# Layer norm, causal latent attention, then a top-2 mixture of experts

A Trainium2 kernel in raw Bass, and a series of changes to it. Each change is traced through the code, then its result is given.

The projection phase normalises eight chunks of 512 tokens, forms q, k and v on the tensor engine, and stores q and k in DRAM as three bf16 parts each. The attention phase walks 16 groups of four heads: the sync engine loads stacked parts into a ring of four `q_st` and `k_st` tiles, the vector engine takes negated row maxima, and these return as extra rows of `q_st` against rows of ones in `k_st`. The scalar engine then exponentiates, GPSIMD masks the diagonal blocks, and the tensor engine multiplies by `v_aug`, whose lanes of ones yield the denominators. Later phases route tokens and run the experts with weights that the sync engine has loaded under `loaded`. Counted semaphores order all engines, and `Stacks` holds the buffers that live through both projection and attention.

## The inputs

The reference program's inputs, by name, type and shape:

~~~text
L0_attn_x: float32 [4, 1024, 256]
L0_attn_W_DKV: float32 [256, 64]
L0_attn_W_UK: float32 [64, 256]
L0_attn_W_UV: float32 [64, 256]
L0_attn_W_UQ: float32 [256, 256]
L0_attn_W_O: float32 [256, 256]
L0_ffn_Wr: float32 [256, 8]
L0_ffn_temp: float32 [1]
L0_ffn_W1: float32 [8, 256, 1024]
L0_ffn_b1: float32 [8, 1024]
L0_ffn_W2: float32 [8, 512, 256]
L0_ffn_b2: float32 [8, 256]
~~~

## The kernel

This version passes the check below. Parts that the changes do not touch are left out, as marked.

~~~python
from contextlib import ExitStack
import concourse.bass as bass
from concourse import mybir
F32 = mybir.dt.float32
BF16 = mybir.dt.bfloat16
I32 = mybir.dt.int32
ALU = mybir.AluOpType
ACT = mybir.ActivationFunctionType
AX = mybir.AxisListType
P = 128
BATCH, SEQ, D = 4, 1024, 256
NTOK = BATCH * SEQ
DC = D // P
LAT = 64
HEADS, HD = 16, 16
QUAD = 4
NQUAD = BATCH * HEADS // QUAD
CHUNK = 512
NCHUNK = NTOK // CHUNK
TPC = CHUNK // P
QT = SEQ // P
EPS = 1e-5
SCALE = HD ** -0.5
EXPERTS, TOP, FF = 8, 2, 512
FC = FF // P
FC_EARLY = 3
PARTS = 3
RUNS = [(0, 0, 3), (3 * HD, 0, 2), (5 * HD, 0, 1)]
STACK = 6 * HD
MAXROWS = STACK + PARTS
MASKED = -3.0e38
def project_phase(nc, block, life, dram, stacks, x, w_dkv, w_uk, w_uv, w_uq):
    with ExitStack() as ctx:
        def sb(name, shape, dt=F32):
            return ctx.enter_context(nc.sbuf_tensor(name, shape, dt))
        def ps(name, shape, dt=F32):
            return ctx.enter_context(nc.psum_tensor(name, shape, dt))
        def sem(name):
            return life.enter_context(nc.semaphore(name))
# ... lines 40 to 73 left out
        mean_var_ok = sem("a_mean_var_ok")
        rstd_ok = sem("a_rstd_ok")
        xn_ok = sem("a_xn_ok")
        xT_ps_ok = sem("a_xT_ps_ok")
# ... lines 78 to 80 left out
        v_ps_ok = sem("a_v_ps_ok")
        v_ok = sem("a_v_ok")
        v_st = pair(sem, "a_v_st")
        qk_ps_ok = [sem(f"a_{qk}_ps_ok") for qk in "qk"]
# ... lines 85 to 95 left out
        def rounds(n, c):
            return n // 2 if isinstance(n, int) else (n - c) // 2
        @block.sync
        def _(sp):
            def load(n, c):
                sp.dma_start(x_in[c][:], x[bass.ds(n * CHUNK, CHUNK), :].rearrange(
                    "(t p) d -> p t d", p=P)).then_inc(x_ok[c], 16)
            def step(n):
                c = n % 2
                if n + 3 < NCHUNK:
                    sp.wait_ge(xn_ok, n + 2)
                    load(n + 3, 1 - c)
                sp.wait_ge(v_ok, n + 2)
                sp.dma_start(dram["v"][bass.ds(n * CHUNK, CHUNK), :].rearrange("(t p) d -> p t d", p=P),
                             v_out[c][:]).then_inc(v_st[c], 16)
                for s, to in enumerate((dram["q_parts"], dram["k_parts"])):
                    sp.wait_ge(part3_ok[s], n + 1)
                    sp.dma_start(to[:, :, :, bass.ds(n * CHUNK, CHUNK)].rearrange("c g q n -> q c g n"),
                                 part[s][c][:]).then_inc(part_out[s][c], 16)
# ... lines 115 to 127 left out
            for n in range(NCHUNK):
                step(n)
                if n == STACKS_AT:
                    stored(NCHUNK // BATCH)
                    for g in range(EARLY_STACKS):
                        stacks.load(sp, g)
            stored(NCHUNK)
        @block.gpsimd
        def _(pool):
            nc.gpsimd.memset(ident[:], 0.0).then_inc(ident0, 1)
            pool.wait_ge(ident0, 1)
            nc.gpsimd.affine_select(out=ident[:], in_=ident[:], compare_op=ALU.not_equal, fill=1.0, base=0,
                                    pattern=[[-1, P]], channel_multiplier=1).then_inc(ident_ok, 1)
            nc.gpsimd.memset(minus_half[:], -0.5).then_inc(ident0, 1)
            stacks.masks(pool)
            pool.wait_ge(ident0, 2)
            def inverse_root(n):
                pool.wait_ge(mean_var_ok, n + 1)
                nc.gpsimd.tensor_scalar(var_eps[:], mean_var[:, :, 1], EPS, None, ALU.add).then_inc(root_chain, 1)
                pool.wait_ge(root_chain, n * 5 + 1)
                nc.gpsimd.tensor_tensor(root[:], var_eps[:], minus_half[:], ALU.pow).then_inc(root_chain, 1)
                pool.wait_ge(root_chain, n * 5 + 2)
                nc.gpsimd.tensor_tensor(newton[:], root[:], root[:], ALU.mult).then_inc(root_chain, 1)
                pool.wait_ge(root_chain, n * 5 + 3)
                nc.gpsimd.tensor_tensor(newton[:], newton[:], var_eps[:], ALU.mult).then_inc(root_chain, 1)
                pool.wait_ge(root_chain, n * 5 + 4)
                nc.gpsimd.tensor_scalar(newton[:], newton[:], -0.5, 1.5, ALU.mult, ALU.add).then_inc(root_chain, 1)
                pool.wait_ge(root_chain, n * 5 + 5)
                nc.gpsimd.tensor_tensor(rstd[:], root[:], newton[:], ALU.mult).then_inc(rstd_ok, 1)
            inverse_root(0)
            pool.wait_ge(w_in, 64)
            for d in range(DC):
                for m in range(DC):
                    nc.gpsimd.tensor_copy(
                        wuq_rh[:, d, m * P:(m + 1) * P].rearrange("p (r h) -> p r h", r=HD),
                        wuq[:, d, m * P:(m + 1) * P].rearrange("p (h r) -> p r h", r=HD)).then_inc(w_order_ok, 1)
            for m in range(DC):
                nc.gpsimd.tensor_copy(wuk_rh[:, m * P:(m + 1) * P].rearrange("p (r h) -> p r h", r=HD),
                                      wuk[:, m * P:(m + 1) * P].rearrange("p (h r) -> p r h", r=HD)).then_inc(
                    w_order_ok, 1)
            inverse_root(1)
            def step(n, c, left):
                if left >= 2:
                    inverse_root(n + 2)
                for s in range(2):
                    pool.wait_ge(part2_ok[s], n + 1)
                    nc.gpsimd.tensor_tensor(part[s][c][:, :, (2, 0)[s], :], rest[s][c][:], part[s][c][:, :, 1, :],
                                            ALU.subtract).then_inc(part3_ok[s], 1)
            for n in range(NCHUNK):
                step(n, n % 2, NCHUNK - 1 - n)
        @block.scalar
        def _(act):
            def turned(n, c):
                act.wait_ge(xT_ps_ok, n + 1)
                nc.scalar.activation(xnT[c][:].rearrange("p c n -> p (c n)"), tv_ps[:], ACT.Copy).then_inc(xnT_ok, 1)
            def first(n, c, s):
                act.wait_ge(qk_ps_ok[s], n + 1)
                act.wait_ge(part_out[s][c], (rounds(n, c) + 1) * 16)
                nc.scalar.activation(part[s][c][:, :, (0, 2)[s], :], qk_ps[s][:], ACT.Copy).then_inc(part1_ok[s], 1)
            def second(n, c, s):
                act.wait_ge(rest_ok[s], n + 2)
                nc.scalar.activation(part[s][c][:, :, 1, :], rest[s][c][:], ACT.Copy).then_inc(part2_ok[s], 1)
            def leave_v(n, c):
                act.wait_ge(v_ps_ok, n + 1)
                act.wait_ge(v_st[c], (rounds(n, c) + 1) * 16)
                nc.scalar.activation(v_out[c][:].rearrange("p t d -> p (t d)"), tv_ps[:], ACT.Copy).then_inc(v_ok, 1)
            def step(n, c, left):
                first(n, c, 0)
                if left >= 1:
                    turned(n + 1, 1 - c)
                first(n, c, 1)
                second(n, c, 0)
                leave_v(n, c)
                second(n, c, 1)
            turned(0, 0)
            steps(act, step)
        @block.vector
        def _(dve):
# ... lines 206 to 219 left out
            def normalise(n, c):
                dve.wait_ge(rstd_ok, n + 1)
                for t in range(TPC):
                    last = nc.vector.tensor_scalar(xn[c][:, t, :], x_in[c][:, t, :], mean_var[:, t, 0:1],
# ... lines 224 to 229 left out
            def step(n, c, left):
                dve.wait_ge(ckv_ps_ok, n + 1)
                nc.vector.tensor_copy(ckvT[:], ckv_ps[0:LAT, :]).then_inc(ckvT_ok, 1)
                if left >= 1:
                    normalise(n + 1, 1 - c)
                if left >= 2:
                    statistics(n + 2, c)
                leave(n, c, 0)
                leave(n, c, 1)
# ... lines 239 to 242 left out
            for s in range(2):
                dve.sem_inc(rest_ok[s], 1)
            dve.sem_inc(v_ok, 1)
            statistics(0, 0)
            normalise(0, 0)
# ... lines 248 to 250 left out
        def _(pe):
            def turn(n, c):
                pe.wait_ge(xn_ok, n + 1)
                if not isinstance(n, int) or n >= 1:
                    pe.wait_ge(v_ok, n)
                for d in range(DC):
                    for t in range(TPC):
# ... lines 258 to 260 left out
            def step(n, c, left):
                pe.wait_ge(xnT_ok, n + 1)
                for d in range(DC):
                    last = nc.tensor.matmul(ckv_ps[0:LAT, :], wdkv[:, d, :], xnT[c][:, d, :], start=(d == 0),
                                            stop=(d == DC - 1))
                last.then_inc(ckv_ps_ok, 1)
                pe.wait_ge(rest_ok[0], n + 1)
                for m in range(DC):
                    for d in range(DC):
                        last = nc.tensor.matmul(qk_ps[0][:, m, :], wuq_rh[:, d, m * P:(m + 1) * P], xnT[c][:, d, :],
                                                start=(d == 0), stop=(d == DC - 1))
                last.then_inc(qk_ps_ok[0], 1)
                if left >= 1:
                    turn(n + 1, 1 - c)
                pe.wait_ge(ckvT_ok, n + 1)
                pe.wait_ge(rest_ok[1], n + 1)
                for m in range(DC):
                    last = nc.tensor.matmul(qk_ps[1][:, m, :], wuk_rh[:, m * P:(m + 1) * P], ckvT[:],
                                            start=True, stop=True)
                last.then_inc(qk_ps_ok[1], 1)
                if left >= 1:
                    pe.wait_ge(xnT_ok, n + 2)
                else:
                    pe.wait_ge(v_ok, n + 1)
                for t in range(TPC):
                    last = nc.tensor.matmul(tv_ps[:, t * D:(t + 1) * D], ckvT[:, t * P:(t + 1) * P], wuv[:],
                                            start=True, stop=True)
                last.then_inc(v_ps_ok, 1)
# ... lines 289 to 292 left out
            steps(pe, step)
        return rest_ok + [v_ok]
RING = 4
EARLY_STACKS = 2
STACKS_AT = 5
LOADS = 2 * len(RUNS)
HALF = 512
PER_HALF = HALF // P
UNITS = QT + PER_HALF
PROB_BLOCKS = [(0, 0), (1, 0), (2, 0), (3, 0), (0, 1), (1, 1), (2, 1), (3, 1), (4, 1), (5, 1), (6, 1), (7, 1)]
MAX_BLOCKS = [(1, 0), (2, 0), (3, 0), (4, 0), (0, 0), (5, 0), (4, 1), (6, 0), (5, 1), (6, 1), (7, 0), (7, 1)]
HALF_DONE = [max(u for u, (_, half) in enumerate(PROB_BLOCKS) if half == h) + 1 for h in range(2)]
class Stacks:
    def __init__(self, nc, life, ctx, dram):
        def sb(name, shape, dt=F32):
            return ctx.enter_context(nc.sbuf_tensor(name, shape, dt, side="right"))
        self.nc, self.dram = nc, dram
        self.ident = sb("b_ident", [P, P], BF16)
        self.mask_max = sb("b_mask_max", [P, HALF])
        self.q = [sb(f"b_q_st{w}", [P, QUAD, SEQ], BF16) for w in range(RING)]
        self.k = [sb(f"b_k_st{w}", [P, QUAD, SEQ], BF16) for w in range(RING)]
        self.v = [sb(f"b_v_in{w}", [P, QT, QUAD * HD]) for w in range(2)]
        self.const0 = life.enter_context(nc.semaphore("b_const0"))
        self.const_ok = life.enter_context(nc.semaphore("b_const_ok"))
        self.ok = [life.enter_context(nc.semaphore(f"b_stack_ok{w}")) for w in range(RING)]
        self.v_ok = [life.enter_context(nc.semaphore(f"b_v_in_ok{w}")) for w in range(2)]
    def load(self, sp, g):
        b, w = divmod(g, RING)
        c, first = divmod(w * QUAD, P // HD)
        for stack, parts, reverse in ((self.q[w], self.dram["q_parts"], False),
                                      (self.k[w], self.dram["k_parts"], True)):
            rows = parts[c].rearrange("g (r h) n -> (g r) h n", r=HD)
            for to, part, n in RUNS:
                start = (PARTS - n if reverse else part) * HD
                sp.dma_start(stack[to:to + n * HD, :, :],
                             rows[start:start + n * HD, first:first + QUAD, b * SEQ:(b + 1) * SEQ]).then_inc(
                    self.ok[w], 16)
        sp.dma_start(self.v[g % 2][:], self.dram["v"].rearrange("(b t p) d -> b p t d", b=BATCH, p=P)[
            b, :, :, w * QUAD * HD:(w + 1) * QUAD * HD]).then_inc(self.v_ok[g % 2], 16)
    def masks(self, pool):
        nc, ident, mask_max = self.nc, self.ident, self.mask_max
        for tile in (ident, mask_max):
            nc.gpsimd.memset(tile[:], 0.0).then_inc(self.const0, 1)
        pool.wait_ge(self.const0, 2)
        nc.gpsimd.affine_select(out=ident[:], in_=ident[:], compare_op=ALU.not_equal, fill=1.0, base=0,
                                pattern=[[-1, P]], channel_multiplier=1).then_inc(self.const_ok, 1)
        nc.gpsimd.affine_select(out=mask_max[:], in_=mask_max[:], compare_op=ALU.is_ge, fill=MASKED,
                                base=HALF - P, pattern=[[-1, HALF]], channel_multiplier=1).then_inc(self.const_ok, 1)
def prob_unit(u):
    j, half = PROB_BLOCKS[u]
    first = max(0, j * P - half * HALF)
    return j, half, first, HALF - first, j >= half * PER_HALF
def max_unit(u):
    i, half = MAX_BLOCKS[u]
    width = min(HALF, (i + 1) * P - half * HALF)
    return i, half, width, i < (half + 1) * PER_HALF
def block_at(k):
    return k // (2 * QUAD) * 2 + k % 2, k % (2 * QUAD) // 2
def index_of(unit, h):
    return unit // 2 * 2 * QUAD + 2 * h + unit % 2
def attention_phase(nc, block, life, dram, stacks, projected, w1, w1_sb, w2, w2_early, loaded):
    NM, NS = 4, 3
    NP = 16
    LEAD = UNITS + 4
    COMBINE_STEPS = 5
    TURN = 2
    TOTAL = NQUAD * UNITS
    LAG = 2
    PER_QUAD = UNITS * QUAD
    HT = QUAD * QT
    DIAGONALS = QUAD * QT
    def turned_at(unit):
        g, u = divmod(unit - TURN, UNITS)
        return g - 1 if u == 0 and 1 <= g <= NQUAD else None
    max_items = []
    for unit in range(TOTAL + TURN + 1):
        if turned_at(unit) is not None:
            max_items.append(("turn", turned_at(unit)))
        if unit < TOTAL:
            max_items += [("score", unit * QUAD + h) for h in range(QUAD)]
    place = {item: k for k, item in enumerate(max_items)}
    with ExitStack() as ctx:
        def sb(name, shape, dt=F32):
            return ctx.enter_context(nc.sbuf_tensor(name, shape, dt))
        def ps(name, shape, dt=F32):
            return ctx.enter_context(nc.psum_tensor(name, shape, dt))
        def sem(name):
            return life.enter_context(nc.semaphore(name))
        def several(make, n, name, *rest):
            return [make(f"{name}{p}", *rest) for p in range(n)]
        ident, mask_max, q_st, k_st, v_in = stacks.ident, stacks.mask_max, stacks.q, stacks.k, stacks.v
        const_ok, stack_ok, v_in_ok = stacks.const_ok, stacks.ok, stacks.v_ok
        v_aug = several(sb, 2, "b_v_aug", [P, QT, QUAD, HD, 2])
        prob = several(sb, NP, "b_prob", [P, HALF])
        neg_max = several(sb, 2, "b_neg_max", [P, 2, QUAD, QT])
        max_part = sb("b_max_part", [P, PARTS, HT], BF16)
        max_rest = sb("b_max_rest", [P, HT])
        max_rows = several(sb, 2, "b_max_rows", [PARTS * HT, P], BF16)
        ctx_out = several(sb, 2, "b_ctx_out", [P, SEQ])
        max_ps = several(ps, NM, "b_max_ps", [P, HALF])
        prob_ps = several(ps, NS, "b_prob_ps", [P, HALF])
        acc_ps = ps("b_acc_ps", [P, HALF])
        ones_ok = sem("b_ones_ok")
        v_aug_ok = sem("b_v_aug_ok")
        max_sc_ok = sem("b_max_sc_ok")
        max_done = sem("b_max_done")
        chain = sem("b_chain")
        max_part_ok = sem("b_max_part_ok")
        rows_ps_ok = sem("b_rows_ps_ok")
        rows_ok = sem("b_rows_ok")
        rows_in = several(sem, RING, "b_rows_in")
        prob_sc_ok = sem("b_prob_sc_ok")
        prob_ok = sem("b_prob_ok")
        causal_ok = sem("b_causal_ok")
        pv_ok = sem("b_pv_ok")
        acc_out = several(sem, 2, "b_acc_out")
        ctx_st = several(sem, 2, "b_ctx_st")
        def turned_ps(g):
            return max_ps[place["turn", g] % NM][0:PARTS * HT, 0:P // 2].bitcast(BF16)
        @block.sync
        def _(sp):
            def load(g):
                if g >= RING:
                    sp.wait_ge(prob_sc_ok, PER_QUAD * (g - RING + 1))
                if g >= 2:
                    sp.wait_ge(v_aug_ok, g - 1)
                stacks.load(sp, g)
            def store(g):
                sp.wait_ge(acc_out[1], g + 1)
                sp.dma_start(dram["ctx"][g], ctx_out[g % 2][:]).then_inc(ctx_st[g % 2], 16)
                sp.dma_start(dram["den"][g * QUAD:(g + 1) * QUAD, :],
                             ctx_out[g % 2][1:P:2 * HD, :]).then_inc(ctx_st[g % 2], 16)
            for g in range(NQUAD + 2):
                if EARLY_STACKS <= g + 1 < NQUAD:
                    load(g + 1)
                if g < EXPERTS:
                    sp.dma_start(w1_sb[:, g, :, :], w1[g].rearrange("(c p) n -> p c n", p=P)).then_inc(loaded, 16)
                elif g < EXPERTS + FC_EARLY:
                    f = g - EXPERTS
                    sp.dma_start(w2_early[f][:], w2.rearrange("e (f p) n -> f p e n", p=P)[f]).then_inc(loaded, 16)
                if 0 <= g - 1 < NQUAD:
                    w = (g - 1) % RING
                    sp.wait_ge(rows_ok, g)
                    for n in range(PARTS):
                        sp.dma_start(q_st[w][STACK + n:STACK + n + 1, :, :].rearrange("o h (t n) -> o (h t) n", n=P),
                                     max_rows[(g - 1) % 2][n * HT:(n + 1) * HT, :]).then_inc(rows_in[w], 16)
                if g >= 2:
                    store(g - 2)
            for p in range(2):
                sp.wait_ge(ctx_st[p], 32 * (NQUAD // 2))
        @block.gpsimd
        def _(pool):
            for n, tile in enumerate(v_aug + k_st):
                nc.gpsimd.memset(tile[:] if n < 2 else tile[STACK:P, :, :], 1.0).then_inc(ones_ok, 1)
                pool.wait_ge(ones_ok, n + 1)
            def v_copy(g):
                pool.wait_ge(v_in_ok[g % 2], 16 * (g // 2 + 1))
                if g >= 2:
                    pool.wait_ge(pv_ok, UNITS * (g - 1))
                nc.gpsimd.tensor_copy(v_aug[g % 2][:, :, :, :, 0], v_in[g % 2][:].rearrange(
                    "p t (h r) -> p t h r", h=QUAD)).then_inc(v_aug_ok, 1)
            v_copy(0)
            for unit in range(TOTAL):
                g, u = divmod(unit, UNITS)
                if u == PER_HALF and g + 1 < NQUAD:
                    v_copy(g + 1)
                for n in range(unit * QUAD, (unit + 1) * QUAD):
                    if prob_unit(block_at(n)[0] % UNITS)[4]:
                        pool.wait_ge(prob_ok, n + 1)
                        nc.gpsimd.affine_select(out=prob[n % NP][:, 0:P], in_=prob[n % NP][:, 0:P],
                                                compare_op=ALU.is_ge, fill=0.0, base=0, pattern=[[1, P]],
                                                channel_multiplier=-1).then_inc(causal_ok, 1)
        @block.vector
        def _(dve):
            def combine(g, step):
                halves = neg_max[g % 2]
                both = halves[:, 0, :, PER_HALF:QT]
                whole = halves[:, 0, :, :].rearrange("p h t -> p (h t)")
                if step == 0:
                    dve.wait_ge(max_done, (g + 1) * PER_QUAD)
                    nc.vector.tensor_tensor(both, both, halves[:, 1, :, PER_HALF:QT], ALU.min).then_inc(chain, 1)
                elif step == 1:
                    if g >= 1:
                        dve.wait_ge(rows_ps_ok, g)
                    dve.wait_ge(chain, 4 * g + 1)
                    nc.vector.tensor_copy(max_part[:, 0, :], whole).then_inc(chain, 1)
                elif step == 2:
                    dve.wait_ge(chain, 4 * g + 2)
                    nc.vector.tensor_tensor(max_rest[:], whole, max_part[:, 0, :], ALU.subtract).then_inc(chain, 1)
                elif step == 3:
                    dve.wait_ge(chain, 4 * g + 3)
                    nc.vector.tensor_copy(max_part[:, 1, :], max_rest[:]).then_inc(chain, 1)
                elif step == 4:
                    dve.wait_ge(chain, 4 * g + 4)
                    nc.vector.tensor_tensor(max_part[:, 2, :], max_rest[:], max_part[:, 1, :],
                                            ALU.subtract).then_inc(max_part_ok, 1)
            for unit in range(TOTAL):
                g = unit // UNITS
                for n in range(unit * QUAD, (unit + 1) * QUAD):
                    block, h = block_at(n)
                    i, half, width, diagonal = max_unit(block % UNITS)
# ... lines 494 to 496 left out
                    if diagonal:
                        nc.vector.tensor_tensor_reduce(scores, scores, mask_max[:, HALF - width:HALF],
                                                       -1.0, -MASKED, ALU.add, ALU.min, to).then_inc(max_done, 1)
                    else:
                        nc.vector.tensor_reduce(to, scores, AX.X, ALU.max, negate=True).then_inc(max_done, 1)
                    if g >= 1 and n - g * PER_QUAD < COMBINE_STEPS:
# ... lines 503 to 506 left out
        def _(act):
            def acc_copy(g, half):
                act.wait_ge(pv_ok, g * UNITS + HALF_DONE[half])
                if g >= 2 and half == 0:
                    act.wait_ge(ctx_st[g % 2], 32 * (g // 2))
                nc.scalar.activation(ctx_out[g % 2][:, half * HALF:(half + 1) * HALF], acc_ps[:],
                                     ACT.Copy).then_inc(acc_out[half], 1)
            def rows_copy(g):
                act.wait_ge(rows_ps_ok, g + 1)
                if g >= 2:
                    act.wait_ge(rows_in[(g - 2) % RING], 16 * PARTS * ((g - 2) // RING + 1))
                nc.scalar.activation(max_rows[g % 2][:], turned_ps(g), ACT.Copy).then_inc(rows_ok, 1)
            for unit in range(-LEAD, TOTAL):
                if turned_at(unit + LEAD) is not None:
                    rows_copy(turned_at(unit + LEAD))
                if unit < 0:
                    continue
                g, u = divmod(unit, UNITS)
                if u == LAG and g >= 1:
                    acc_copy(g - 1, 1)
                if u == HALF_DONE[0] + LAG:
                    acc_copy(g, 0)
                for n in range(unit * QUAD, (unit + 1) * QUAD):
                    width = prob_unit(block_at(n)[0] % UNITS)[3]
                    act.wait_ge(prob_sc_ok, n + 1)
                    if n >= NP:
                        act.wait_ge(pv_ok, block_at(n - NP)[0] + 1)
                    nc.scalar.activation(prob[n % NP][:, 0:width], prob_ps[n % NS][:, 0:width], ACT.Exp,
                                         scale=SCALE).then_inc(prob_ok, 1)
            acc_copy(NQUAD - 1, 1)
        @block.tensor
        def _(pe):
            def bank_free(item):
# ... lines 540 to 542 left out
                if kind == "score":
                    pe.wait_ge(max_done, n + 1)
                else:
                    pe.wait_ge(rows_ok, n + 1)
            def max_scores(n):
# ... lines 548 to 551 left out
                if u == 0 and h == 0:
                    pe.wait_ge(stack_ok[g % RING], 16 * LOADS * (g // RING + 1))
                bank_free(item)
                out = max_ps[place[item] % NM]
                nc.tensor.matmul(out[:, 0:width], q_st[g % RING][0:STACK, h, i * P:(i + 1) * P],
                                 k_st[g % RING][0:STACK, h, half * HALF:half * HALF + width],
                                 start=True, stop=True).then_inc(max_sc_ok, 1)
            def prob_scores(n):
# ... lines 560 to 562 left out
                if unit == 0 and h == 0:
                    pe.wait_ge(ones_ok, RING + 2)
                if u == 0 and h == 0:
                    pe.wait_ge(rows_in[g % RING], 16 * PARTS * (g // RING + 1))
                if n >= NS:
                    pe.wait_ge(prob_ok, n - NS + 1)
                q0 = half * HALF + first
                nc.tensor.matmul(prob_ps[n % NS][:, 0:width], k_st[g % RING][0:MAXROWS, h, j * P:(j + 1) * P],
                                 q_st[g % RING][0:MAXROWS, h, q0:q0 + width], start=True,
                                 stop=True).then_inc(prob_sc_ok, 1)
            def products(unit):
# ... lines 574 to 581 left out
                if diagonal:
                    cut = sum(prob_unit(block_at(n)[0])[4] for n in range(index_of(u, QUAD - 1) + 1))
                    pe.wait_ge(causal_ok, g * DIAGONALS + cut)
                else:
                    pe.wait_ge(prob_ok, index_of(unit, QUAD - 1) + 1)
                for h in range(QUAD):
                    mm = nc.tensor.matmul(acc_ps[32 * h:32 * h + 2 * HD, first:first + width],
                                          v_aug[g % 2][:, j, h, :, :].rearrange("p r s -> p (r s)"),
                                          prob[index_of(unit, h) % NP][:, 0:width],
                                          start=(j == 0), stop=(j == (PER_HALF if half == 0 else QT) - 1),
                                          tile_position=(0, 32 * h))
                mm.then_inc(pv_ok, 1)
            def max_rows_transposed(g):
                pe.wait_ge(max_part_ok, g + 1)
                bank_free(("turn", g))
                nc.tensor.transpose(turned_ps(g), max_part[:].rearrange("p a n -> p (a n)"), ident[:]).then_inc(
                    rows_ps_ok, 1)
            pe.wait_ge(const_ok, 2)
            for projection_read in projected:
                pe.wait_ge(projection_read, NCHUNK + 1)
            for unit in range(TOTAL + LEAD + LAG):
                if turned_at(unit) is not None:
                    max_rows_transposed(turned_at(unit))
                for n in range(unit * QUAD, (unit + 1) * QUAD):
                    if unit < TOTAL:
                        max_scores(n)
                    if 0 <= unit - LEAD < TOTAL:
                        prob_scores(n - LEAD * QUAD)
                if unit - LEAD - LAG >= 0:
                    products(unit - LEAD - LAG)
BT = SEQ // P
REGION = NTOK + P
ROW_W, ROW_ID, ROW = D, D + 1, D + 2
SLOT_TILES = (TOP * NTOK + EXPERTS * (P - 1)) // P
ROW_BUFS = 5
SLOT_UNROLL = 2 * ROW_BUFS
SLOT_LEAD = 2 + (SLOT_TILES - 2) % SLOT_UNROLL
SPARE = SLOT_TILES + 1 - TOP * NTOK // P
OUT_ROWS = NTOK + P
def mixed_phase(nc, dram, x, w_o, w_r, temp, b_dram, w2, w1_sb, w2_early, loaded, out):
    with ExitStack() as ctx:
        def sb(name, shape, dt=F32):
            return ctx.enter_context(nc.sbuf_tensor(name, shape, dt))
# ... lines 625 to 627 left out
        bias = [sb("m_b1", [P, EXPERTS, 2 * FF]), sb("m_b2", [P, EXPERTS, D])]
        w2_sb = w2_early + [sb(f"m_w2_{f}", [P, EXPERTS, D]) for f in range(FC_EARLY, FC)]
        weights = (w1_sb, w2_sb, bias, loaded)
        route_phase(nc, dram, x, w_o, w_r, temp, b_dram, w2, weights, ident, tile_expert, tile_row, out)
        expert_phase(nc, dram, weights, ident, tile_expert, tile_row, out)
def route_phase(nc, dram, x, w_o, w_r, temp, b_dram, w2, weights, ident, tile_expert, tile_row, out):
    _, w2_sb, bias, loaded = weights
    BIG = 3.0e38
    PAIRS = BT // 2
    SPREADS = DC * SEQ // CHUNK
    with ExitStack() as ctx:
        def sb(name, shape, dt=F32):
            return ctx.enter_context(nc.sbuf_tensor(name, shape, dt))
        def ps(name, shape, dt=F32):
            return ctx.enter_context(nc.psum_tensor(name, shape, dt))
        def sem(name):
            return ctx.enter_context(nc.semaphore(name))
# ... lines 645 to 684 left out
        before = sb("r_before", [P, P], BF16)
        ones = sb("r_ones", [P, P], BF16)
        ones_row = sb("r_ones_row", [P, EXPERTS * BT])
        running = sb("r_running", [P, EXPERTS, BT])
# ... lines 689 to 744 left out
        def _(sp):
            def load(b):
                if b:
                    sp.wait_ge(inv_den_ok, b)
                sp.dma_start(den_in[:], dram["den"][b * HEADS:(b + 1) * HEADS, :].rearrange(
                    "h (t n) -> (h t) n", n=P)).then_inc(den_in_ok, 16)
                if b:
                    sp.wait_ge(proj_ok, b * PAIRS)
                context = dram["ctx"].rearrange("g (q s) n -> s (g q) n", s=2)[0]
                sp.dma_start(heads[:], context[b * D:(b + 1) * D, :].rearrange("(c p) n -> p c n", p=P)).then_inc(
                    ctx_in_ok, 16)
                if b:
                    sp.wait_ge(x2_ok, b * PAIRS)
                if b == 0:
                    sp.dma_start(wo[:], w_o.rearrange("(c p) n -> p c n", p=P)).then_inc(small_in, 16)
                    sp.dma_start(wr[:], w_r.rearrange("(c p) n -> p c n", p=P)).then_inc(small_in, 16)
                    sp.dma_start(temp_in[:], temp.rearrange("(o n) -> o n", o=1).to_broadcast([P, 1])).then_inc(
                        small_in, 16)
                sp.dma_start(x_in[:], x[b * SEQ:(b + 1) * SEQ, :].rearrange("(t p) d -> p t d", p=P)).then_inc(
                    x_in_ok, 16)
            load(0)
            for b in range(BATCH):
                if b + 1 < BATCH:
                    load(b + 1)
                for f in range(FC_EARLY, FC) if b == 0 else ():
                    sp.dma_start(w2_sb[f][:], w2.rearrange("e (f p) n -> f p e n", p=P)[f]).then_inc(loaded, 16)
                for e in range(b * EXPERTS // BATCH, (b + 1) * EXPERTS // BATCH):
                    for n in range(2):
                        sp.dma_start(bias[n][:, e, :], b_dram[n][e:e + 1, :].to_broadcast(
                            [P, b_dram[n].shape[1]])).then_inc(loaded, 16)
                sp.wait_ge(x2_ok, (b + 1) * PAIRS)
                sp.dma_start(out[b * SEQ:(b + 1) * SEQ, :].rearrange("(t p) d -> p t d", p=P),
# ... lines 777 to 789 left out
        def _(pool):
# ... lines 791 to 793 left out
            nc.gpsimd.affine_select(out=spread[:].rearrange("p c t (h r) -> p c t h r", r=HD),
                                    in_=spread[:].rearrange("p c t (h r) -> p c t h r", r=HD),
                                    compare_op=ALU.not_equal, fill=1.0, base=0,
                                    pattern=[[-BT * per_chunk, DC], [-1, BT], [-BT, per_chunk], [0, HD]],
                                    channel_multiplier=1).then_inc(const_ok, 1)
            nc.gpsimd.memset(ident[:], 0.0).then_inc(zeroed, 1)
            nc.gpsimd.memset(before[:], 1.0).then_inc(zeroed, 1)
            nc.gpsimd.memset(pad_row[:], 0.0).then_inc(zeroed, 1)
            pool.wait_ge(zeroed, 4)
            nc.gpsimd.affine_select(out=ident[:], in_=ident[:], compare_op=ALU.not_equal, fill=1.0, base=0,
                                    pattern=[[-1, P]], channel_multiplier=1).then_inc(const_ok, 1)
            nc.gpsimd.affine_select(out=before[:], in_=before[:], compare_op=ALU.is_gt, fill=0.0, base=0,
                                    pattern=[[1, P]], channel_multiplier=-1).then_inc(const_ok, 1)
            for tile, pattern, base0, by in ((order, [[0, BT], [-1, EXPERTS]], EXPERTS, 0),
                                             (token_f, [[P, BT]], 0, 1),
                                             (tile_index, [[1, SLOT_TILES + 1]], 0, 0),
                                             (region, [[REGION, EXPERTS]], 0, 0)):
                nc.gpsimd.iota(tile[:], pattern, base=base0, channel_multiplier=by,
                               allow_small_or_imprecise_dtypes=True).then_inc(const_ok, 1)
            nc.gpsimd.iota(pad_row[:, ROW_ID:ROW].bitcast(I32), [[0, 1]], base=NTOK,
                           channel_multiplier=1).then_inc(pad_row_ok, 1)
# ... lines 815 to 833 left out
        def _(dve):
# ... lines 835 to 958 left out
            then(nc.vector.reciprocal(inv_temp[:], temp_in[:]))
            dve.wait_ge(const_ok, 7)
            for b in range(BATCH):
                if b + 1 < BATCH:
# ... lines 963 to 972 left out
        def _(act):
            def take_root(b):
                act.wait_ge(inv_var_ok, b + 1)
                nc.scalar.activation(root[:], inv_var[:], ACT.Sqrt).then_inc(root_ok, 1)
            take_root(0)
            for b in range(BATCH):
                for t in range(PAIRS):
                    act.wait_ge(xnT_ps_ok, b * PAIRS + t + 1)
                    nc.scalar.activation(xnT[t % 2][:].rearrange("p t c n -> p (t c n)"), xnT_ps[:],
                                         ACT.Copy).then_inc(xnT_ok, 1)
                if b + 1 < BATCH:
                    take_root(b + 1)
                act.wait_ge(gap_ok, b + 1)
                nc.scalar.activation(power[:], gap[:], ACT.Exp).then_inc(power_ok, 1)
                if b:
                    act.wait_ge(second_in_slot, 16 * BT * b)
                nc.scalar.activation(second_row[:, :, 0:D], first_row[b % 2][:, :, 0:D],
                                     ACT.Copy).then_inc(copy_ok, 1)
        @block.tensor
        def _(pe):
# ... lines 993 to 1032 left out
            def counts(b):
# ... lines 1034 to 1036 left out
                nc.tensor.matmul(router_ps[:, 2, :], ones[:], flat, start=True,
                                 stop=True).then_inc(counts_ok, 1)
            pe.wait_ge(const_ok, 1)
            for k in range(SPREADS):
                spread_out(0, k)
            pe.wait_ge(const_ok, 3)
            pe.wait_ge(small_in, 48)
            for t in range(PAIRS):
# ... lines 1045 to 1057 left out
def expert_phase(nc, dram, weights, ident, tile_expert, tile_row, out):
    with ExitStack() as ctx:
        def sb(name, shape, dt=F32):
            return ctx.enter_context(nc.sbuf_tensor(name, shape, dt))
        def ps(name, shape, dt=F32):
            return ctx.enter_context(nc.psum_tensor(name, shape, dt))
        def sem(name):
            return ctx.enter_context(nc.semaphore(name))
        U, B = SLOT_UNROLL, ROW_BUFS
        LOOPS = (SLOT_TILES - SLOT_LEAD) // U
# ... lines 1068 to 1113 left out
        def _(sp):
            def load(n, c):
                row = sp.value_load(tile_row[0:1, n:n + 1] if isinstance(n, int) else tile_row[0:1, bass.ds(n, 1)],
                                    min_val=0, max_val=EXPERTS * REGION + (SPARE - 1) * P)
                sp.dma_start(rows[c % B][:], dram["rows"][bass.ds(row, P), :]).then_inc(rows_ok[c % B], 16)
            for n in range(SLOT_LEAD + 1):
                if n >= B:
                    sp.wait_ge(y_ok, n + 1)
                load(n, n)
            with sp.Fori(0, LOOPS) as it:
                for c in range(SLOT_LEAD, SLOT_LEAD + U):
                    sp.wait_ge(y_ok, it * U + c + 2)
                    load(it * U + c + 1, c + 1)
        @block.gpsimd
        def _(pool):
            pool.sem_inc(landed, B)
            def add(n, c):
                pool.wait_ge(y_ok, n + 1 + B)
                pool.sem_inc(turn, 1)
                nc.gpsimd.indirect_dma_start(
                    out=out, out_offset=bass.IndirectOffsetOnAxis(ap=token[c % B][:], axis=0), in_=y[c % B][:],
                    in_offset=None, compute_op=ALU.add).then_inc(added, 16)
                pool.wait_ge(added, (n + 1) * 16)
                pool.sem_inc(landed, 1)
            for n in range(SLOT_LEAD):
                add(n, n)
            with pool.Fori(0, LOOPS) as it:
                for c in range(SLOT_LEAD, SLOT_LEAD + U):
                    add(it * U + c, c)
        @block.vector
        def _(dve):
            dve.sem_inc(y_ok, B)
            dve.wait_ge(loaded, 16 * (3 * EXPERTS + FC))
            def rows_turned(n, c):
                dve.wait_ge(rowsT_ps_ok, n + 1)
# ... lines 1149 to 1176 left out
            def step(n, c, value):
                if value is None or n + 1 < SLOT_TILES:
                    rows_turned(n + 1, c + 1)
                if value is None or n < SLOT_TILES:
                    gated(n, c)
                if value is None or n >= 2:
                    weighted(n - 2, c - 2)
# ... lines 1184 to 1186 left out
        def _(act):
            def silu(n, c):
                act.wait_ge(g_sum_ok, n + 1)
                nc.scalar.activation(gate[c % 2][:], g_sum[c % 2][:], ACT.Silu).then_inc(gate_ok, 1)
            def hidden_turned(n, c):
                act.wait_ge(hiddenT_ps_ok, n + 1)
                nc.scalar.activation(hiddenT[c % 2][:], hiddenT_ps[:], ACT.Copy).then_inc(hiddenT_ok, 1)
            def step(n, c, value):
                if value is None or n < SLOT_TILES:
                    silu(n, c)
                if value is None or 1 <= n <= SLOT_TILES:
                    hidden_turned(n - 1, c - 1)
            steps(act, step)
        @block.tensor
        def _(pe):
# ... lines 1202 to 1234 left out
            def step(n, c, value):
                if value is None or n + 1 < SLOT_TILES:
                    rows_turned(n + 1, c + 1)
                if value is None or n < SLOT_TILES:
                    up(n, c, expert_of(n))
                if value is None or n >= 2:
                    down(n - 2, c - 2, expert_of(n - 2))
                if value is None or 1 <= n <= SLOT_TILES:
                    hidden_turned(n - 1, c - 1)
            rows_turned(0, 0)
            pe.wait_ge(loaded, 16 * (3 * EXPERTS + FC))
            steps(pe, step)
def build(nc, x, w_dkv, w_uk, w_uv, w_uq, w_o, w_r, temp, w1, b1, w2, b2, out):
    dram = {
        "q_parts": nc.dram_tensor("q_parts", [DC, PARTS, P, NTOK], BF16).ap(),
        "k_parts": nc.dram_tensor("k_parts", [DC, PARTS, P, NTOK], BF16).ap(),
        "v": nc.dram_tensor("v_rows", [NTOK, D], F32).ap(),
        "ctx": nc.dram_tensor("ctx_cols", [NQUAD, P, SEQ], F32).ap(),
        "den": nc.dram_tensor("ctx_dens", [BATCH * HEADS, SEQ], F32).ap(),
        "rows": nc.dram_tensor("slot_rows", [EXPERTS * REGION + SPARE * P, ROW], F32).ap(),
    }
    x = x.rearrange("b t d -> (b t) d")
    with ExitStack() as ctx:
        with ExitStack() as life, ExitStack() as stack_room, nc.Block() as block:
            stacks = Stacks(nc, life, stack_room, dram)
            projected = project_phase(nc, block, life, dram, stacks, x, w_dkv, w_uk, w_uv, w_uq)
            w1_sb = ctx.enter_context(nc.sbuf_tensor("w1_sb", [P, EXPERTS, DC, 2 * FF], F32))
            w2_early = [ctx.enter_context(nc.sbuf_tensor(f"w2_sb{f}", [P, EXPERTS, D], F32))
                        for f in range(FC_EARLY)]
            loaded = ctx.enter_context(nc.semaphore("loaded"))
            attention_phase(nc, block, life, dram, stacks, projected, w1, w1_sb, w2, w2_early, loaded)
        mixed_phase(nc, dram, x, w_o, w_r, temp, (b1, b2), w2, w1_sb, w2_early, loaded, out)
_INS = ["L0_attn_x", "L0_attn_W_DKV", "L0_attn_W_UK", "L0_attn_W_UV", "L0_attn_W_UQ", "L0_attn_W_O", "L0_ffn_Wr",
        "L0_ffn_temp", "L0_ffn_W1", "L0_ffn_b1", "L0_ffn_W2", "L0_ffn_b2"]
def kernel(**inputs):
# ... lines 1270 to 1274 left out
    for name in _INS:
        a = _np.ascontiguousarray(inputs[name])
        arrays[f"in_{name}"] = a
        args.append(nc.dram_tensor(f"in_{name}", a.shape, mybir.dt.from_np(a.dtype), kind="ExternalInput").ap())
    args.append(nc.dram_tensor("out_dram", (OUT_ROWS, D), F32, kind="ExternalOutput").ap())
# ... lines 1280 to 1283 left out
~~~

## The check

Each version is built for the chip and then run in the instruction-level simulator with its race detector on. The run must end, and the outputs must be finite and agree with the reference within bounds. A version can fail by a data race (a PSUM bank conflict among them), a semaphore race, a deadlock, NaN or inf, wrong values, a read of memory that it has not written, or a refusal by the build. The simulator fills memory that was never written with NaN and refuses most reads of bytes that still belong to an earlier tile.

## Change 1, to the kernel above

~~~diff
--- before.py
+++ after.py
@@ -169,6 +169,7 @@
             def step(n, c, left):
                 if left >= 2:
                     inverse_root(n + 2)
+                stacks.ones(n)
                 for s in range(2):
                     pool.wait_ge(part2_ok[s], n + 1)
                     nc.gpsimd.tensor_tensor(part[s][c][:, :, (2, 0)[s], :], rest[s][c][:], part[s][c][:, :, 1, :],
@@ -312,8 +313,10 @@
         self.q = [sb(f"b_q_st{w}", [P, QUAD, SEQ], BF16) for w in range(RING)]
         self.k = [sb(f"b_k_st{w}", [P, QUAD, SEQ], BF16) for w in range(RING)]
         self.v = [sb(f"b_v_in{w}", [P, QT, QUAD * HD]) for w in range(2)]
+        self.v_aug = [sb(f"b_v_aug{w}", [P, QT, QUAD, HD, 2]) for w in range(2)]
         self.const0 = life.enter_context(nc.semaphore("b_const0"))
         self.const_ok = life.enter_context(nc.semaphore("b_const_ok"))
+        self.ones_ok = life.enter_context(nc.semaphore("b_ones_ok"))
         self.ok = [life.enter_context(nc.semaphore(f"b_stack_ok{w}")) for w in range(RING)]
         self.v_ok = [life.enter_context(nc.semaphore(f"b_v_in_ok{w}")) for w in range(2)]
     def load(self, sp, g):
@@ -329,6 +332,10 @@
                     self.ok[w], 16)
         sp.dma_start(self.v[g % 2][:], self.dram["v"].rearrange("(b t p) d -> b p t d", b=BATCH, p=P)[
             b, :, :, w * QUAD * HD:(w + 1) * QUAD * HD]).then_inc(self.v_ok[g % 2], 16)
+    def ones(self, n):
+        tiles = [tile[:] for tile in self.v_aug] + [tile[STACK:P, :, :] for tile in self.k]
+        if n < len(tiles):
+            self.nc.gpsimd.memset(tiles[n], 1.0).then_inc(self.ones_ok, 1)
     def masks(self, pool):
         nc, ident, mask_max = self.nc, self.ident, self.mask_max
         for tile in (ident, mask_max):
@@ -381,8 +388,8 @@
         def several(make, n, name, *rest):
             return [make(f"{name}{p}", *rest) for p in range(n)]
         ident, mask_max, q_st, k_st, v_in = stacks.ident, stacks.mask_max, stacks.q, stacks.k, stacks.v
-        const_ok, stack_ok, v_in_ok = stacks.const_ok, stacks.ok, stacks.v_ok
-        v_aug = several(sb, 2, "b_v_aug", [P, QT, QUAD, HD, 2])
+        v_aug = stacks.v_aug
+        const_ok, stack_ok, v_in_ok, ones_ok = stacks.const_ok, stacks.ok, stacks.v_ok, stacks.ones_ok
         prob = several(sb, NP, "b_prob", [P, HALF])
         neg_max = several(sb, 2, "b_neg_max", [P, 2, QUAD, QT])
         max_part = sb("b_max_part", [P, PARTS, HT], BF16)
@@ -392,7 +399,6 @@
         max_ps = several(ps, NM, "b_max_ps", [P, HALF])
         prob_ps = several(ps, NS, "b_prob_ps", [P, HALF])
         acc_ps = ps("b_acc_ps", [P, HALF])
-        ones_ok = sem("b_ones_ok")
         v_aug_ok = sem("b_v_aug_ok")
         max_sc_ok = sem("b_max_sc_ok")
         max_done = sem("b_max_done")
@@ -425,26 +431,25 @@
             for g in range(NQUAD + 2):
                 if EARLY_STACKS <= g + 1 < NQUAD:
                     load(g + 1)
-                if g < EXPERTS:
-                    sp.dma_start(w1_sb[:, g, :, :], w1[g].rearrange("(c p) n -> p c n", p=P)).then_inc(loaded, 16)
-                elif g < EXPERTS + FC_EARLY:
-                    f = g - EXPERTS
-                    sp.dma_start(w2_early[f][:], w2.rearrange("e (f p) n -> f p e n", p=P)[f]).then_inc(loaded, 16)
                 if 0 <= g - 1 < NQUAD:
                     w = (g - 1) % RING
                     sp.wait_ge(rows_ok, g)
                     for n in range(PARTS):
                         sp.dma_start(q_st[w][STACK + n:STACK + n + 1, :, :].rearrange("o h (t n) -> o (h t) n", n=P),
                                      max_rows[(g - 1) % 2][n * HT:(n + 1) * HT, :]).then_inc(rows_in[w], 16)
+                if 1 <= g <= EXPERTS:
+                    sp.dma_start(w1_sb[:, g - 1, :, :], w1[g - 1].rearrange("(c p) n -> p c n", p=P)).then_inc(
+                        loaded, 16)
+                elif EXPERTS < g <= EXPERTS + FC_EARLY:
+                    f = g - 1 - EXPERTS
+                    sp.dma_start(w2_early[f][:], w2.rearrange("e (f p) n -> f p e n", p=P)[f]).then_inc(loaded, 16)
                 if g >= 2:
                     store(g - 2)
             for p in range(2):
                 sp.wait_ge(ctx_st[p], 32 * (NQUAD // 2))
         @block.gpsimd
         def _(pool):
-            for n, tile in enumerate(v_aug + k_st):
-                nc.gpsimd.memset(tile[:] if n < 2 else tile[STACK:P, :, :], 1.0).then_inc(ones_ok, 1)
-                pool.wait_ge(ones_ok, n + 1)
+            pool.wait_ge(ones_ok, len(v_aug) + RING)
             def v_copy(g):
                 pool.wait_ge(v_in_ok[g % 2], 16 * (g // 2 + 1))
                 if g >= 2:
~~~

The change moves `v_aug` and `ones_ok` into `Stacks`, issues the ones memsets one per projection step without waits on `ones_ok` between them, and loads `w1_sb` and `w2_early` one turn later, after the `max_rows` copies. Two things are to be checked: whether the increments of `ones_ok` by successive memsets are ordered as its waits require, and whether `v_aug` shares no bytes with live buffers of `project_phase`.

`if n < len(tiles)` lets through 2 + 4 = 6 memsets in steps 0 to 5, each adding 1 to `ones_ok`. The waits for `len(v_aug) + RING` and `RING + 2` both ask for 6, the whole total, so no order among the increments is needed. `v_aug` comes from `stack_room`, which opens before `project_phase` and stays open past it, so its bytes are held beside those of the projection's own `ctx`.

What decides is the instruction in front of a memset. In step 2, `inverse_root(4)` ends by writing `rstd` on 128 partitions, and Pool does not wait on `rstd_ok`. The next instruction sets `self.k[0]` from `STACK` = 96 to 127. By the Trainium skill's page "GPSIMD Engine Reference", consecutive Pool instructions are no barrier between Q7 cores. Core 6 writes partitions 96–111 of `rstd`; the memset's shares count from its first partition, so core 0 writes 96–111 there.

Both may write those partitions at once, which is a data race. The following subtract into `part` is equally unguarded against the memset, but it is issued later.

Verdict: it fails with a data race.

Result: the version failed with a data race.

~~~text
RaceCondition: Serialization hazard (Pool instruction with Q7 core 6 writing SBUF partitions 96-111 then Pool instruction with Q7 core 0 writing SBUF partitions 96-111): the earlier instruction is Pool instruction #54 and engine Pool is only synchronized with Pool instructions through #53 when the current instruction issues; two Q7 cores both reading, or both writing, the same 16 SBUF partitions at the same time can corrupt data and hang the Pool engine (seen on trn2 hardware). Make the Pool engine wait for the earlier instruction's completion before it issues the current one.
Earlier instruction:
I-238 :  PL TensorTensor wait:S[a_root_chain]>=25 out=[dt.float32@a_rstd_set:[[4, 128], [1, 4]]] in=[dt.float32@a_root_set:[[4, 128], [1, 4]], dt.float32@a_newton_set:[[4, 128], [1, 4]]] op=AluOpType.mult  update:S[a_rstd_ok]++1
[cut]
~~~

## Change 2, to the kernel above

~~~diff
--- before.py
+++ after.py
@@ -169,6 +169,10 @@
             def step(n, c, left):
                 if left >= 2:
                     inverse_root(n + 2)
+                    if n < stacks.ONES:
+                        pool.wait_ge(rstd_ok, n + 3)
+                        stacks.ones(n)
+                        pool.wait_ge(stacks.ones_ok, n + 1)
                 for s in range(2):
                     pool.wait_ge(part2_ok[s], n + 1)
                     nc.gpsimd.tensor_tensor(part[s][c][:, :, (2, 0)[s], :], rest[s][c][:], part[s][c][:, :, 1, :],
@@ -312,8 +316,10 @@
         self.q = [sb(f"b_q_st{w}", [P, QUAD, SEQ], BF16) for w in range(RING)]
         self.k = [sb(f"b_k_st{w}", [P, QUAD, SEQ], BF16) for w in range(RING)]
         self.v = [sb(f"b_v_in{w}", [P, QT, QUAD * HD]) for w in range(2)]
+        self.v_aug = [sb(f"b_v_aug{w}", [P, QT, QUAD, HD, 2]) for w in range(2)]
         self.const0 = life.enter_context(nc.semaphore("b_const0"))
         self.const_ok = life.enter_context(nc.semaphore("b_const_ok"))
+        self.ones_ok = life.enter_context(nc.semaphore("b_ones_ok"))
         self.ok = [life.enter_context(nc.semaphore(f"b_stack_ok{w}")) for w in range(RING)]
         self.v_ok = [life.enter_context(nc.semaphore(f"b_v_in_ok{w}")) for w in range(2)]
     def load(self, sp, g):
@@ -329,6 +335,10 @@
                     self.ok[w], 16)
         sp.dma_start(self.v[g % 2][:], self.dram["v"].rearrange("(b t p) d -> b p t d", b=BATCH, p=P)[
             b, :, :, w * QUAD * HD:(w + 1) * QUAD * HD]).then_inc(self.v_ok[g % 2], 16)
+    ONES = 2 + RING
+    def ones(self, n):
+        tiles = [tile[:] for tile in self.v_aug] + [tile[STACK:P, :, :] for tile in self.k]
+        self.nc.gpsimd.memset(tiles[n], 1.0).then_inc(self.ones_ok, 1)
     def masks(self, pool):
         nc, ident, mask_max = self.nc, self.ident, self.mask_max
         for tile in (ident, mask_max):
@@ -381,8 +391,8 @@
         def several(make, n, name, *rest):
             return [make(f"{name}{p}", *rest) for p in range(n)]
         ident, mask_max, q_st, k_st, v_in = stacks.ident, stacks.mask_max, stacks.q, stacks.k, stacks.v
-        const_ok, stack_ok, v_in_ok = stacks.const_ok, stacks.ok, stacks.v_ok
-        v_aug = several(sb, 2, "b_v_aug", [P, QT, QUAD, HD, 2])
+        v_aug = stacks.v_aug
+        const_ok, stack_ok, v_in_ok, ones_ok = stacks.const_ok, stacks.ok, stacks.v_ok, stacks.ones_ok
         prob = several(sb, NP, "b_prob", [P, HALF])
         neg_max = several(sb, 2, "b_neg_max", [P, 2, QUAD, QT])
         max_part = sb("b_max_part", [P, PARTS, HT], BF16)
@@ -392,7 +402,6 @@
         max_ps = several(ps, NM, "b_max_ps", [P, HALF])
         prob_ps = several(ps, NS, "b_prob_ps", [P, HALF])
         acc_ps = ps("b_acc_ps", [P, HALF])
-        ones_ok = sem("b_ones_ok")
         v_aug_ok = sem("b_v_aug_ok")
         max_sc_ok = sem("b_max_sc_ok")
         max_done = sem("b_max_done")
@@ -425,26 +434,25 @@
             for g in range(NQUAD + 2):
                 if EARLY_STACKS <= g + 1 < NQUAD:
                     load(g + 1)
-                if g < EXPERTS:
-                    sp.dma_start(w1_sb[:, g, :, :], w1[g].rearrange("(c p) n -> p c n", p=P)).then_inc(loaded, 16)
-                elif g < EXPERTS + FC_EARLY:
-                    f = g - EXPERTS
-                    sp.dma_start(w2_early[f][:], w2.rearrange("e (f p) n -> f p e n", p=P)[f]).then_inc(loaded, 16)
                 if 0 <= g - 1 < NQUAD:
                     w = (g - 1) % RING
                     sp.wait_ge(rows_ok, g)
                     for n in range(PARTS):
                         sp.dma_start(q_st[w][STACK + n:STACK + n + 1, :, :].rearrange("o h (t n) -> o (h t) n", n=P),
                                      max_rows[(g - 1) % 2][n * HT:(n + 1) * HT, :]).then_inc(rows_in[w], 16)
+                if 1 <= g <= EXPERTS:
+                    sp.dma_start(w1_sb[:, g - 1, :, :], w1[g - 1].rearrange("(c p) n -> p c n", p=P)).then_inc(
+                        loaded, 16)
+                elif EXPERTS < g <= EXPERTS + FC_EARLY:
+                    f = g - 1 - EXPERTS
+                    sp.dma_start(w2_early[f][:], w2.rearrange("e (f p) n -> f p e n", p=P)[f]).then_inc(loaded, 16)
                 if g >= 2:
                     store(g - 2)
             for p in range(2):
                 sp.wait_ge(ctx_st[p], 32 * (NQUAD // 2))
         @block.gpsimd
         def _(pool):
-            for n, tile in enumerate(v_aug + k_st):
-                nc.gpsimd.memset(tile[:] if n < 2 else tile[STACK:P, :, :], 1.0).then_inc(ones_ok, 1)
-                pool.wait_ge(ones_ok, n + 1)
+            pool.wait_ge(ones_ok, stacks.ONES)
             def v_copy(g):
                 pool.wait_ge(v_in_ok[g % 2], 16 * (g // 2 + 1))
                 if g >= 2:
~~~

The change moves `v_aug` and `ones_ok` into `Stacks`, issues the ones memsets during projection between waits on `rstd_ok` and `ones_ok`, and shifts the `w1_sb` and `w2_early` loads one turn later. Two things are to be checked: whether the guards `left >= 2` and `n < stacks.ONES` admit all six memsets with reachable waits, and whether `v_aug` shares no bytes with live buffers of `project_phase`.

Pool runs `step(n, n % 2, NCHUNK - 1 - n)` for `n` = 0 to 7. `left >= 2` admits `n` up to 5 and `n < stacks.ONES` admits `n` below 6, so six memsets are issued. After `inverse_root(n + 2)` exactly `n + 3` `rstd` writes have been issued, and after `stacks.ones(n)` exactly `n + 1` memsets. Each wait therefore asks for instructions already issued, and both are reachable.

These waits also keep Q7 cores apart. A memset of `tile[STACK:P, :, :]` starts at partition 96, where core 0 takes 96–111, the group that core 6 writes in a 128-partition instruction. The `rstd_ok` wait finishes everything ahead, since the Trainium skill's page "TensorE: Matmul & The Clock Gate" gives each Q7 a strict FIFO. The `ones_ok` wait finishes the memset before the subtracts into `part`.

`Stacks` takes `v_aug` from `stack_room`, which is open throughout `project_phase`, while the projection's buffers come from its own `ctx`; held together, they have separate bytes. The weight loads remain 8 in turns 1 to 8 and 3 in turns 9 to 11.

Verdict: it passes the check.

Result: the version passed the check.

## Change 3, on top of change 2

~~~diff
--- before.py
+++ after.py
@@ -169,10 +169,6 @@
             def step(n, c, left):
                 if left >= 2:
                     inverse_root(n + 2)
-                    if n < stacks.ONES:
-                        pool.wait_ge(rstd_ok, n + 3)
-                        stacks.ones(n)
-                        pool.wait_ge(stacks.ones_ok, n + 1)
                 for s in range(2):
                     pool.wait_ge(part2_ok[s], n + 1)
                     nc.gpsimd.tensor_tensor(part[s][c][:, :, (2, 0)[s], :], rest[s][c][:], part[s][c][:, :, 1, :],
@@ -452,7 +448,9 @@
                 sp.wait_ge(ctx_st[p], 32 * (NQUAD // 2))
         @block.gpsimd
         def _(pool):
-            pool.wait_ge(ones_ok, stacks.ONES)
+            for n, tile in enumerate(v_aug + k_st):
+                nc.gpsimd.memset(tile[:] if n < 2 else tile[STACK:P, :, :], 1.0).then_inc(ones_ok, 1)
+                pool.wait_ge(ones_ok, n + 1)
             def v_copy(g):
                 pool.wait_ge(v_in_ok[g % 2], 16 * (g // 2 + 1))
                 if g >= 2:
~~~

The change removes the ones memsets and their waits from the projection step and issues them at the start of the attention phase's gpsimd block, with `v_aug` and `ones_ok` still held by `Stacks`. Two things are to be checked: whether `ones_ok` reaches `RING + 2` only after all six memsets, and whether each `v_aug` memset completes before `v_copy` writes that tile.

With the calls gone from `step`, nothing in the projection raises `ones_ok`, so it is 0 when the attention loop starts. `enumerate(v_aug + k_st)` has 2 + 4 = 6 entries, each memset adds 1, and `Stacks.ones`, the other place that increments the semaphore, is no longer called. `pe.wait_ge(ones_ok, RING + 2)` asks for 6 and passes only after the sixth memset. The sync engine's stack loads fill `k_st` rows 0 to 95 (48 + 32 + 16), clear of the tails at 96 to 127.

Memsets 0 and 1 fill the `v_aug` tiles, and Pool waits for counts 1 and 2 right behind them. `v_copy(0)` comes after the whole loop, at count 6, and `v_copy(g + 1)` is later still, so each tile is filled before its copy.

The core shares hold too. The projection's last subtracts and the `v_aug` memsets all span 128 partitions, so a given core keeps the same 16. The first tail memset, which moves core 0 to partitions 96–111, is issued only after count 2; each Q7 works in strict order, so all earlier Pool work has finished by then.

Verdict: it passes the check.

Result: the version passed the check.

## Change 4, on top of change 2

~~~diff
--- before.py
+++ after.py
@@ -452,7 +452,9 @@
                 sp.wait_ge(ctx_st[p], 32 * (NQUAD // 2))
         @block.gpsimd
         def _(pool):
-            pool.wait_ge(ones_ok, stacks.ONES)
+            for n, tile in enumerate(v_aug + k_st):
+                nc.gpsimd.memset(tile[:] if n < 2 else tile[STACK:P, :, :], 1.0).then_inc(ones_ok, 1)
+                pool.wait_ge(ones_ok, n + 1)
             def v_copy(g):
                 pool.wait_ge(v_in_ok[g % 2], 16 * (g // 2 + 1))
                 if g >= 2:
~~~

The change replaces the attention phase's gpsimd wait on `ones_ok` with a loop that memsets `v_aug` and the tails of `k_st`, and keeps the projection step's memsets. Two things are to be checked: whether each `pool.wait_ge(ones_ok, n + 1)` orders its memset before `v_copy`, and whether the tensor engine's wait for `RING + 2` orders its reads of `k_st` after every memset.

The version it starts from issues six memsets in projection steps 0 to 5 and waits for each, so `ones_ok` already stands at 6 when the attention loop starts. The loop's `pool.wait_ge(ones_ok, n + 1)` asks for 1 to 6. Every one of these is satisfied on arrival, so none waits for the memset in front of it.

Memset 1 fills `v_aug[1]`: 128 partitions of 1024 words, with core 6 on partitions 96–111. The wait for 2 passes, and memset 2 writes `tile[STACK:P, :, :]` of `k_st[0]`, 32 partitions from 96, where core 0 takes 96–111. A Q7 core goes on when its own share is done, so core 0 can start there while core 6 is still writing. Two cores writing one group of 16 partitions is a hazard even though the tiles differ: a data race.

The tensor engine's wait for `RING + 2` = 6 is likewise met by the projection's increments, so it does not order reads of `k_st` after the new memsets. Those reads are ordered by another path: `prob_scores` first waits on `rows_in`, whose copies SP issues after `load(2)` has waited on `v_aug_ok`, and each Q7 runs `v_copy(0)` behind the memsets.

Verdict: it fails with a data race.

Result: the version failed with a data race.

~~~text
RaceCondition: Serialization hazard (Pool instruction with Q7 core 6 writing SBUF partitions 96-111 then Pool instruction with Q7 core 0 writing SBUF partitions 96-111): the earlier instruction is Pool instruction #90 and engine Pool is only synchronized with Pool instructions through #84 when the current instruction issues; two Q7 cores both reading, or both writing, the same 16 SBUF partitions at the same time can corrupt data and hang the Pool engine (seen on trn2 hardware). Make the Pool engine wait for the earlier instruction's completion before it issues the current one.
Earlier instruction:
I-912 :  PL Memset wait:S[b_ones_ok]>=1 out=[dt.float32@b_v_aug1_set:[[1024, 128], [1, 1024]]] mode=Const constant=1065353216  update:S[b_ones_ok]++1
Current instruction:
[cut]
~~~
